# A change to a kernel

A Trainium2 kernel in raw Bass. Each change is traced through the code before it is run; then its result is given, and at the end why.

## The inputs

The reference program's inputs, by name, type and shape:

~~~text
x: float32 [32, 256, 256]
ctx_1024: float32 [32, 256, 256]
g_xattn: float32 [2]
g_ffn: float32 [2]
L0_xattn_Wq: float32 [256, 256]
L0_xattn_bq: float32 [256]
L0_xattn_Wk: float32 [256, 16]
L0_xattn_bk: float32 [16]
L0_xattn_Wv: float32 [256, 16]
L0_xattn_bv: float32 [16]
L0_xattn_Wo: float32 [256, 256]
L0_xattn_bo: float32 [256]
L0_ffn_norm1_w: float32 [256]
L0_ffn_w1: float32 [1024, 256]
L0_ffn_act_scale: float32 [1]
L0_ffn_act_bias: float32 [1]
L0_ffn_norm2_w: float32 [1024]
L0_ffn_w2: float32 [256, 1024]
L1_xattn_Wq: float32 [256, 256]
L1_xattn_Wkv: float32 [32, 256]
L1_xattn_Wc: float32 [256, 256]
L1_ffn_n1_w: float32 [256]
L1_ffn_n2_w: float32 [256]
L1_ffn_wq: float32 [256, 256]
L1_ffn_wk: float32 [256, 256]
L1_ffn_wv: float32 [256, 256]
L1_ffn_wo: float32 [256, 256]
L1_ffn_qn_w: float32 [16]
L1_ffn_kn_w: float32 [16]
L1_ffn_gate_w: float32 [4, 256]
L1_ffn_e0_up: float32 [512, 256]
L1_ffn_e0_down: float32 [256, 512]
L1_ffn_e1_w1: float32 [512, 256]
L1_ffn_e1_w2: float32 [512, 256]
L1_ffn_e1_down: float32 [256, 512]
L1_ffn_e2_l1: float32 [512, 256]
L1_ffn_e2_l2: float32 [512, 512]
L1_ffn_e2_l3: float32 [512, 512]
L1_ffn_e2_l4: float32 [256, 512]
L1_ffn_e3_down: float32 [256, 256]
L1_ffn_e3_up: float32 [512, 256]
L1_ffn_e3_out: float32 [256, 512]
~~~

## The kernel

This version passes the check below. Parts that the changes do not touch are left out, as marked.

~~~python
import concourse.bass as bass
from concourse import mybir
from contextlib import ExitStack
F32 = mybir.dt.float32
BF16 = mybir.dt.bfloat16
U32 = mybir.dt.uint32
ALU = mybir.AluOpType
ACT = mybir.ActivationFunctionType
AX = mybir.AxisListType
P = 128
B, S, D = 32, 256, 256
NT = B * S // P
H, DK = 16, 16
DC = D // P
# ... lines 15 to 17 left out
E = 4
LN_EPS, EPS_NORM, EPS_Q, EPS_RMS = 1e-5, 1e-8, 1e-5, 1.1920929e-07
RND = 12582912.0
NEG = -1e30
Q_PART = (0, 0, 0, 1, 1, 2)
K_PART = (0, 1, 2, 0, 1, 0)
KR = 16 * len(Q_PART)
def sl(i, n):
    return bass.ds(i, n)
ORDERS = {
    "A": "p0 s0 T1- s1 h h OT- h h p1 s2 h h PR- h h p2 hi s3 h h h s4 h mid v0 h h s5 h T0 s6 h NM s7 v1",
# ... lines 29 to 34 stand in the diff
        self.x_rows = a["x"].rearrange("b (t p) d -> p (b t) d", p=P)
        self.out_rows = out.rearrange("b (t p) d -> p (b t) d", p=P)
    def build(self):
        nc = self.nc
        with ExitStack() as c:
            def sb(name, shape, dt=F32):
                return c.enter_context(nc.sbuf_tensor(name, shape, dt))
            self.X = sb("x_all", [P, NT, D])
            self.ST = sb("row_stats", [P, NT, 6])
            self.MEAN = sb("mean", [P, NT])
            self.RSTD = sb("rstd", [P, NT])
            self.RRMS = sb("rrms", [P, NT])
            self.WTS = sb("wts", [P, NT, E])
# ... lines 48 to 53 stand in the diff
            self.k1_dram = nc.dram_tensor("k1_parts", (2, 3, DK, S), BF16, kind="Internal").ap()
            self.nm_dram = nc.dram_tensor("max_parts", (2, 3, 32, P), BF16, kind="Internal").ap()
            self.np_step, self.np_var, self.np_root = [c.enter_context(nc.semaphore(f"np_{name}"))
                                                       for name in ("step", "var_ready", "root_ready")]
# ... lines 58 to 68 stand in the diff
            self.experts()
    def load_phase(self):
        nc, a = self.nc, self.a
        with ExitStack() as c:
            def sem(name):
# ... lines 74 to 79 stand in the diff
            @block.sync
            def _(sp):
                for n in range(4):
                    sp.dma_start(self.X[:, n * n4:(n + 1) * n4, :], self.x_rows[:, n * n4:(n + 1) * n4, :]).then_inc(x_in[n], 16)
                sp.dma_start(G[:, 0:2], a["g_xattn"][None, :].broadcast_to((P, 2))).then_inc(gates_in, 16)
                sp.dma_start(G[:, 2:4], a["g_ffn"][None, :].broadcast_to((P, 2))).then_inc(gates_in, 16)
            @block.gpsimd
            def _(pool):
                nc.gpsimd.memset(self.IDF[:], 0.0).then_inc(ident, 1)
                nc.gpsimd.memset(self.IDB[:], 0.0).then_inc(ident, 1)
                pool.wait_ge(ident, 2)
                for m in (self.IDF, self.IDB):
                    nc.gpsimd.affine_select(out=m[:], in_=m[:], compare_op=ALU.not_equal, fill=1.0, base=0,
                                            pattern=[[-1, P]], channel_multiplier=1).then_inc(ident, 1)
                pool.wait_ge(ident, 4)
            @block.scalar
            def _(act):
                act.wait_ge(gates_in, 32)
                nc.scalar.activation(self.TG[:], G[:], ACT.Tanh).then_inc(gates, 1)
                act.wait_ge(gates, 1)
            @block.vector
            def _(dve):
                for n in range(4):
                    dve.wait_ge(x_in[n], 16)
                    with dve.Fori(n * n4 // 4, (n + 1) * n4 // 4) as j:
                        for k in range(4):
# ... lines 106 to 111 stand in the diff
            step, sq_in, sq_out = self.np_step, self.np_var, self.np_root
            n, roots_before = [self.np_steps], self.np_roots
            V = c.enter_context(nc.sbuf_tensor(f"np{tag}_v", [P, NT], F32))
            T = c.enter_context(nc.sbuf_tensor(f"np{tag}_t", [P, NT], F32))
            R = c.enter_context(nc.sbuf_tensor(f"np{tag}_r", [P, NT], F32))
            U = c.enter_context(nc.sbuf_tensor(f"np{tag}_u", [P, NT], F32))
            block = c.enter_context(nc.Block())
            st, n_roots = self.ST, 1 if rms_eps is None else 2
            v = nc.vector
            @block.vector
            def _(dve):
                def link(ins):
                    n[0] += 1
                    ins.then_inc(step, 1)
                    dve.wait_ge(step, n[0])
                def rsqrt(out, root, k):
                    v.tensor_scalar(U[:], R[:], 0.0, None, ALU.add).then_inc(sq_in, 1)
                    dve.wait_ge(sq_out, roots_before + k)
                    link(v.reciprocal(out[:], root[:]))
# ... lines 131 to 154 left out
            def _(act):
                for k in range(n_roots):
                    act.wait_ge(sq_in, roots_before + k + 1)
                    nc.scalar.activation(T[:], R[:], ACT.Sqrt).then_inc(sq_out, 1)
            self.np_steps, self.np_roots = n[0], roots_before + n_roots
    def attention(self, kind):
        nc, a = self.nc, self.a
        mha, gathered = kind == "D", kind == "C"
        L = kind.lower()
        with ExitStack() as c:
            def sb(name, shape, dt=F32):
                return c.enter_context(nc.sbuf_tensor(f"{L}_{name}", shape, dt))
            def sem(name):
                return c.enter_context(nc.semaphore(f"{L}_{name}"))
            OW = MW if mha else D
            QW = 3 * D if mha else D
            Wq = sb("wq", [P, DC, QW])
            Wo = sb("wo", [P, DC, OW])
            KVW = P + DK
            Wkv = None if mha else sb("wkv", [P, DC, KVW])
            CTX = None if mha else sb("ctx", [P, 2, DC, S])
            PB = sb("part_bias", [P, 3])
            FB = sb("free_bias", [P, D + DK])
            XN = sb("xn", [P, 2, D])
            XNT = sb("xnt", [P, DC, S])
            nk = 4 if mha else 3
            QF = sb("qf", [P, nk, S])
# ... lines 182 to 185 left out
            VH = H if mha else 1
            VW = 32
            VS = sb("v_staged", [P, 2, VH, DK])
            VP = sb("v_ones", [P, 2, 2, VH, VW])
            NM = sb("neg_max", [P, 2 * H])
            NMR = sb("neg_max_rest", [P, 2 * H])
            NMS = sb("neg_max_parts", [P, 3, 2 * H], BF16)
            NMT = sb("neg_max_t", [3 * 2 * H, 2, P], BF16)
            EX = sb("exps", [P, 8, 2, 512])
            OV = sb("o_raw", [P, 2, 512])
            REC = sb("rec", [P, 16])
            HOLD = sb("hold", [P, 1])
            POOL_HOLD = sb("pool_hold", [P, 1])
            O = sb("o", [P, 2, D])
            OT = sb("o_t", [P, DC, S])
            if gathered:
                MX = sb("mx8", [P, 2, 8])
                IX = sb("ix8", [P, 2, 8], U32)
                IXF = sb("ixf", [P, 2])
                IOTA = sb("iota", [P, S])
                OH = sb("onehot", [P, 2, S], BF16)
                OHT = sb("onehot_t", [P, 2, S])
                KVP = sb("kvp", [P, 2, KVW])
            if mha:
# ... lines 210 to 216 left out
                XR = sb("x1", [P, 2, D])
                YB = sb("y", [P, 2, D])
            W_, PVB = self.PS[:, 0, :], self.PS[:, 1, :]
# ... lines 220 to 223 left out
            w_in, consts = sem("weights_in"), sem("consts")
            ctx_in = [] if mha else [sem(f"ctx_in{n}") for n in range(2)]
            xn_ready = sem("xn_ready")
            work_full, work_free = sem("work_full"), sem("work_free")
# ... lines 228 to 231 left out
            scores_ready, scores_used = sem("scores_ready"), sem("scores_used")
            nm_step = sem("neg_max_step")
            nm_out = [sem(f"neg_max_out{n}") for n in range(2)]
            nm_in = [sem(f"neg_max_in{n}") for n in range(2)]
            st_ready, exp_ready, pv_done, ov_ready = sem("scores_t_ready"), sem("exp_ready"), sem("pv_done"), sem("o_raw_ready")
            rec_ready, stats = sem("rec_ready"), sem("stats")
            if not mha:
                kf_ready = sem("kf_ready")
            if kind != "A":
                prep_step = sem("prep_step")
            if kind == "A":
                x_biased = sem("x_plus_bias")
# ... lines 244 to 281 left out
            def at(i, d, j, n):
                m = n + d
                return i + d, j + m // 2, m % 2
# ... lines 285 to 294 left out
            def known(b, least):
                return not (isinstance(b, int) and b < least)
# ... lines 297 to 316 left out
                def ctx(b, j, n):
                    if mha:
                        return
                    if known(b, 2):
                        sp.wait_ge(parts_ready, b - 1)
                    sp.dma_start(CTX[:, n, :, :], a["ctx_t"][sl(b, 1)].rearrange("o (c p) s -> p (o c) s", p=P)).then_inc(ctx_in[n], 16)
# ... lines 323 to 388 left out
                def tail():
                    if mha:
                        y_store(B - 1)
                        sp.wait_ge(y_out, 16 * B)
# ... lines 393 to 396 left out
                def const(ins):
                    cn[0] += 1
                    ins.then_inc(consts, 1)
                    pool.wait_ge(consts, cn[0])
# ... lines 401 to 439 left out
                def prologue():
                    for b in range(2):
                        prep(b, 0, b, nth(b - 2, V_ITEM))
                def step(i, j, n):
                    if not (isinstance(i, int) and i + 2 >= B):
                        prep(*at(i, 2, j, n), nth(i, V_ITEM))
# ... lines 446 to 510 left out
                def raw_half(b, k):
                    act.wait_ge(pv_done, 2 * b + k + 1)
                    s_.activation(OV[:, k], PVB, ACT.Copy).then_inc(ov_ready, 1)
                def item(x, i):
                    if x[0] == "p":
                        prep(int(x[1]), i + 2, nth(i, x))
                    elif x == "OT-":
                        evac(nth(i, x), OT[:], W2)
# ... lines 519 to 599 left out
                def row_max(b, h):
                    dve.wait_ge(scores_ready, H * b + h + 1)
                    v.tensor_reduce(NM[:, 2 * h:2 * h + 2], sc_slot[h % 2].rearrange("p (t k) -> p t k", t=2),
                                    AX.X, ALU.max, negate=True).then_inc(scores_used, 1)
# ... lines 604 to 687 left out
                def tail():
                    for x in ("T1-", "OT-", "PR-"):
                        item(x, B, B // 2, 0)
                    dve.wait_ge(stats, 2 * B)
                steps(dve.Fori, prologue, step, tail)
            @block.tensor
            def _(pe):
# ... lines 695 to 698 left out
                def use(w):
                    if known(w, 1):
                        pe.wait_ge(work_free, w)
                def transpose_rows(src, off=0):
                    for cc in range(DC):
                        for t in range(2):
                            i = tr(W_[:, cc * S + t * P:cc * S + (t + 1) * P], src[:, t, off + cc * P:off + (cc + 1) * P], self.IDF[:])
                    i.then_inc(work_full, 1)
# ... lines 707 to 788 left out
                def values(b, n, half):
# ... lines 790 to 792 left out
                    if known(b, 1) or half:
                        pe.wait_ge(ov_ready, 2 * b + half)
# ... lines 795 to 813 left out
                def item(x, i, j, n):
# ... lines 815 to 817 left out
                    elif x in ("T0", "T1-"):
# ... lines 819 to 822 left out
                        for u in range(4):
                            t_ = tr(W_[:, u * P:(u + 1) * P], OV[:, k, u * P:(u + 1) * P], self.IDF[:])
                        t_.then_inc(work_full, 1)
# ... lines 826 to 828 left out
                    elif x == "PR-":
                        use(w)
                        for t in range(2):
                            for cc in range(DC):
                                t_ = mm(W_[:, t * OW:(t + 1) * OW], OT[:, cc, t * P:(t + 1) * P], Wo[:, cc], start=cc == 0, stop=cc == DC - 1)
                        t_.then_inc(work_full, 1)
                    elif x == "NM":
                        pe.wait_ge(nm_step, 4 * (i + 2))
                        use(w)
                        tr(WB[0:3 * 2 * H, 0:P], NMS[:].rearrange("p t u -> p (t u)"), self.IDB[:]).then_inc(work_full, 1)
                def prologue():
# ... lines 840 to 842 left out
                    pe.wait_ge(consts, N_CONST)
                    for h in range(H):
                        scores(0, 0, 0, h)
                    item("NM", -1, -1, 1)
                def step(i, j, n):
                    h = 0
                    for x in ORDER:
                        if not there(i, x):
                            continue
                        if x[0] == "s":
                            scores_t(i, j, n, int(x[1]))
                        elif x == "h":
                            scores(*at(i, 1, j, n), h)
                            h += 1
                        elif x[0] == "v":
                            values(i, n, int(x[1]))
                        elif x in ITEMS:
                            item(x, i, j, n)
                def tail():
# ... lines 862 to 867 stand in the diff
        with ExitStack() as c:
            def sb(name, shape, dt=F32):
                return c.enter_context(nc.sbuf_tensor(f"b_{name}", shape, dt))
            def sem(name):
                return c.enter_context(nc.semaphore(f"b_{name}"))
            WF = sb("w_float", [P, 2, KH1 * HID1])
            W1 = sb("w1", [P, KH1, HID1], BF16)
            W2 = sb("w2", [P, KH2, D], BF16)
            N1 = sb("n1", [P, D])
            N2 = sb("n2", [P, HID1])
            AB = sb("act_scale_bias", [P, 2])
            ONES = sb("ones", [P, P])
# ... lines 880 to 887 left out
            S1 = sb("s1", [P, 4])
# ... lines 889 to 894 left out
            S2 = sb("s2", [P, 12])
# ... lines 896 to 901 left out
            PS = self.PS
# ... lines 903 to 908 left out
            w_in, ones, sums, w_sum, w_ready = sem("w_in"), sem("ones"), sem("sums"), sem("w_sum"), sem("w_ready")
            q_ready, qt_ready, qt_evac = sem("q_ready"), sem("qt_psum"), sem("qt_sbuf")
            h_ready, r_ready, g_ready, sq_ready = sem("h_ready"), sem("relu_ready"), sem("g_ready"), sem("sum_sq_ready")
            rs_ready = sem("relu_scaled")
            ms_ready, root_ready, q2f_ready, y2_ready = sem("ms_ready"), sem("root_ready"), sem("q2_float_ready"), sem("y2_ready")
            q2_ready, q2t_ready, q2t_evac, y_ready, y_used = sem("q2_ready"), sem("q2t_psum"), sem("q2t_sbuf"), sem("y_ready"), sem("y_used")
            c1_ready, front_step, back_step, stats = sem("c1_ready"), sem("front_step"), sem("back_step"), sem("stats")
            block = c.enter_context(nc.Block())
            def steps(loop, step):
# ... lines 918 to 924 left out
            def there(t, d):
                return not isinstance(t, int) or 0 <= t + d < NT
            def known(t, least):
                return not (isinstance(t, int) and t < least)
            @block.sync
            def _(sp):
                sp.dma_start(WF[:, 0, :].rearrange("p (c h) -> p c h", c=KH1), a["B_w1"].rearrange("(c p) h -> p c h", p=P)).then_inc(w_in, 16)
                sp.dma_start(WF[:, 1, :].rearrange("p (c h) -> p c h", c=KH2), a["B_w2"].rearrange("(c p) h -> p c h", p=P)).then_inc(w_in, 16)
                sp.dma_start(N1[:], a["L0_ffn_norm1_w"][None, :].broadcast_to((P, D))).then_inc(w_in, 16)
                sp.dma_start(N2[:], a["L0_ffn_norm2_w"][None, :].broadcast_to((P, HID1))).then_inc(w_in, 16)
# ... lines 935 to 937 left out
            def _(pool):
# ... lines 939 to 1000 left out
            def _(dve):
# ... lines 1002 to 1018 left out
                NF, NB = 7, 9
# ... lines 1020 to 1170 left out
    def experts(self):
# ... lines 1172 to 1180 left out
        NBLK = sum(blocks.values())
        RING = 5
        def known(g, least):
            return not (isinstance(g, int) and g < least)
        def steps(loop, step, extra=0):
# ... lines 1186 to 1192 left out
        with ExitStack() as c:
            def sb(name, shape, dt=F32):
                return c.enter_context(nc.sbuf_tensor(f"e_{name}", shape, dt))
            def sem(name):
                return c.enter_context(nc.semaphore(f"e_{name}"))
            W = {n: sb(n, [P, chunks[n], blocks[n] * P]) for n in blocks}
            WO = {n: sb(n, [P, 4, MW]) for n, _, _ in outs}
            GW = sb("gate", [P, DC, E])
# ... lines 1201 to 1208 left out
            def norm(g, n):
                for t in range(TG_):
                    i = nc.vector.tensor_scalar(XF[:, n, t], self.X[:, sl(4 * g + t, 1), :].rearrange("p o d -> p (o d)"),
                                                self.RSTD[:, sl(4 * g + t, 1)], None, ALU.mult)
                return i
            with ExitStack() as rc:
                def rsem(name):
                    return rc.enter_context(nc.semaphore(f"r_{name}"))
# ... lines 1217 to 1254 left out
                def _(act):
                    def step(g, j, n):
                        act.wait_ge(t_ready, g + 1)
                        if known(g, 2):
                            act.wait_ge(l_ready, g - 1)
                        nc.scalar.activation(XT[:, n], tb[n], ACT.Copy).then_inc(t_evac, 1)
                    steps(act.Fori, step)
# ... lines 1262 to 1304 left out
                def step(g, j, n):
                    load(g, j, n)
                    sp.wait_ge(o_used, 16 * g + 16)
                    sp.dma_start(self.out_rows[:, sl(4 * g, 4), :], Y[:, n]).then_inc(y_out[n], 16)
# ... lines 1309 to 1443 left out
        "A_wkv": _np.concatenate([_np.tile(g["L0_xattn_Wk"], (1, rep)), g["L0_xattn_Wv"]], axis=1),
        "A_part_bias": _np.stack([g["L0_xattn_bq"][:P], g["L0_xattn_bq"][P:], _np.tile(g["L0_xattn_bk"], rep)], axis=1),
# ... lines 1446 to 1450 left out
        "C_wkv": _np.concatenate([_np.tile(g["L1_xattn_Wkv"][:DK].T, (1, rep)), g["L1_xattn_Wkv"][DK:].T], axis=1),
# ... lines 1452 to 1469 left out
~~~

## The check

Each version is built for the chip and then run in the instruction-level simulator with its race detector on. The run must end, and the outputs must be finite and agree with the reference within bounds. A version can fail by a data race, a semaphore race, a deadlock, NaN or inf, wrong values, a read of memory that it has not written, or a refusal by the build. The simulator fills memory that was never written with NaN and refuses most reads of bytes that still belong to an earlier tile.

## Change 1, to the kernel above

~~~diff
--- before.py
+++ after.py
@@ -29,6 +29,18 @@
     "C": "s0 T1- s1 p0 p1 OT- s2 h p2 h h PR- h h s3 p4 h p3 h h p5 h h hi s4 v0 h s5 h mid h s6 h h h T0 NM s7 v1",
     "D": "p0 s0 T1- s1 p1 p2 OT- s2 PR- s3 p3 h h r0 h h s4 h v0 h h T0 h s5 r1 s6 h h p4 h h p5 h hi h h mid h NM s7 v1",
 }
+PAIR_PE = {
+    "A": "v1- p0 t0 s0 s1 t1 s2 p1 t2 s3 t3 s4 T1- t4 s5 t5 s6 p2 t6 s7 t7 s8 OT- t8 s9 t9 s10 v0 t10 s11 t11 s12 PR- t12 s13 t13 s14 s15 T0 t14 t15 NM",
+    "C": "v1- p0 t0 s0 s1 t1 s2 p1 t2 s3 t3 s4 T1- p2 t4 s5 t5 s6 p4 t6 s7 t7 s8 OT- t8 s9 t9 s10 v0 p3 t10 s11 t11 s12 PR- p5 t12 s13 t13 s14 s15 T0 t14 t15 NM",
+}
+PAIR_ACT = {
+    "A": "v1- t0 p0 t1 t2 p1 t3 t4 t5 t6 p2 t7 t8 OT- t9 t10 t11 v0 t12 t13 t14 t15 NM",
+    "C": "v1- t0 p0 t1 t2 p1 t3 t4 t5 t6 p4 t7 t8 OT- t9 t10 t11 v0 p3 t12 p5 t13 t14 t15 NM",
+}
+PAIR_DVE = {
+    "A": "s0 s1 s2 s3 s4 s5 T1- s6 s7 s8 s9 p2 s10 N s11 s12 PR- s13 s14 s15 NM T0",
+    "C": "s0 s1 s2 s3 s4 s5 T1- p2 s6 s7 s8 s9 s10 N s11 s12 PR- s13 s14 p5 s15 NM T0",
+}
 class Kernel:
     def __init__(self, nc, a, out):
         self.nc, self.a, self.out = nc, a, out
@@ -48,6 +60,8 @@
             self.TG = sb("tanh_gates", [P, 4])
             self.IDF = sb("ident_f", [P, P])
             self.IDB = sb("ident_b", [P, P], BF16)
+            self.PAIR = sb("pair_mask", [P, 2])
+            self.SEL = sb("max_row_select", [P, 2, P], BF16)
             self.PS = c.enter_context(nc.psum_tensor("psum", [P, 8, 512], F32))
             self.q_dram = nc.dram_tensor("q_parts", (2, 3, DK, H, S), BF16, kind="Internal").ap()
             self.k_dram = nc.dram_tensor("k_parts", (2, 3, DK, H, S), BF16, kind="Internal").ap()
@@ -58,11 +72,11 @@
             self.np_steps, self.np_roots = 0, 0
             self.load_phase()
             self.norm_params("a", LN_EPS, None)
-            self.attention("A")
+            self.mqa("A")
             self.norm_params("b", LN_EPS, EPS_NORM)
             self.bit_ffn()
             self.norm_params("c", LN_EPS, None)
-            self.attention("C")
+            self.mqa("C")
             self.norm_params("d", LN_EPS, EPS_RMS)
             self.attention("D")
             self.norm_params("e", EPS_RMS, None, raw=True)
@@ -74,6 +88,8 @@
                 return c.enter_context(nc.semaphore("ld_" + name))
             x_in = [sem(f"x_in{n}") for n in range(4)]
             gates_in, ident, stats, gates = sem("gates_in"), sem("ident"), sem("stats"), sem("gates")
+            marks = sem("marks")
+            MARK = c.enter_context(nc.sbuf_tensor("select_column", [P, 2], F32))
             G = c.enter_context(nc.sbuf_tensor("gates_raw", [P, 4], F32))
             block = c.enter_context(nc.Block())
             n4 = NT // 4
@@ -106,6 +122,17 @@
                             nc.vector.bn_stats(self.ST[:, sl(4 * j + k, 1), :].rearrange("p o s -> p (o s)"),
                                                self.X[:, sl(4 * j + k, 1), :].rearrange("p o d -> p (o d)")).then_inc(stats, 1)
                 dve.wait_ge(stats, NT)
+                dve.wait_ge(ident, 4)
+                rows = self.IDF[:].rearrange("p (r c) -> p r c", r=4)
+                for e in range(2):
+                    nc.vector.tensor_reduce(self.PAIR[:, e:e + 1], rows[:, :, e * DK:(e + 1) * DK], AX.XY, ALU.add).then_inc(marks, 1)
+                thirds = self.IDF[:].rearrange("p (r t m) -> p r t m", r=4, m=2)
+                for m in range(2):
+                    nc.vector.tensor_reduce(MARK[:, m:m + 1], thirds[:, :, 0:3, m], AX.XY, ALU.add).then_inc(marks, 1)
+                dve.wait_ge(marks, 4)
+                for m in range(2):
+                    nc.vector.tensor_copy(self.SEL[:, m, :], MARK[:, m:m + 1].broadcast_to((P, P))).then_inc(marks, 1)
+                dve.wait_ge(marks, 6)
     def norm_params(self, tag, eps, rms_eps, raw=False):
         nc = self.nc
         with ExitStack() as c:
@@ -862,6 +889,577 @@
                     for x in ("T1-", "OT-", "PR-"):
                         item(x, B, B // 2, 0)
                 steps(pe.Fori, prologue, step, tail)
+    def mqa(self, kind):
+        nc, a = self.nc, self.a
+        gathered = kind == "C"
+        L = kind.lower()
+        with ExitStack() as c:
+            def sb(name, shape, dt=F32):
+                return c.enter_context(nc.sbuf_tensor(f"{L}_{name}", shape, dt))
+            def sem(name):
+                return c.enter_context(nc.semaphore(f"{L}_{name}"))
+            KVW = P + DK
+            Wq = sb("wq", [P, DC, D])
+            Wo = sb("wo", [P, DC, D])
+            Wkv = sb("wkv", [P, DC, KVW])
+            CTX = sb("ctx", [P, 2, DC, S])
+            PB = sb("part_bias", [P, 3])
+            FB = sb("free_bias", [P, D + DK])
+            XN = sb("xn", [P, 2, D])
+            XNT = sb("xnt", [P, DC, S])
+            QF = sb("q", [P, 2, 2, S])
+            QE = sb("q_by_parity", [P, 2, 2, 2, S])
+            KF = sb("k", [P, 2, S])
+            KT = sb("k_stationary", [P, 2, S])
+            KE = sb("k_by_parity", [P, 2, 2, S])
+            VS = sb("v_staged", [P, 2, 2, DK])
+            VP = sb("v_ones", [P, 2, 2, 32])
+            NM = sb("neg_max", [P, 2, 2, 4, 2])
+            NMR = sb("neg_max_rest", [P, 2, 2, 4, 2])
+            NMS = sb("neg_max_parts", [P, 4, P], BF16)
+            NMT = sb("neg_max_t", [P, 2, 512], BF16)
+            EX = sb("exps", [P, 16, 512])
+            OV = sb("o_raw", [P, 2, 512])
+            REC = sb("rec", [P, 16])
+            O = sb("o", [P, 2, D])
+            OT = sb("o_t", [P, DC, S])
+            POOL_HOLD = sb("pool_hold", [P, 1])
+            POOL_DUMP = sb("pool_dump", [P, 8])
+            if gathered:
+                HOLD = sb("hold", [P, 1])
+                MX = sb("mx8", [P, 2, 8])
+                IX = sb("ix8", [P, 2, 8], U32)
+                IXF = sb("ixf", [P, 2])
+                IOTA = sb("iota", [P, S])
+                OH = sb("onehot", [P, 2, S], BF16)
+                OHT = sb("onehot_t", [P, 2, S])
+                KVP = sb("kvp", [P, 2, KVW])
+            sc_bank = [self.PS[:, k, :] for k in range(3)]
+            st_bank = [self.PS[:, 3 + k, :] for k in range(3)]
+            w_bank = [self.PS[:, 6 + k, :] for k in range(2)]
+            w_bank_b = [self.PS[:, 6 + k, :].bitcast(BF16) for k in range(2)]
+            w_in, consts = sem("weights_in"), sem("consts")
+            ctx_in = [sem(f"ctx_in{n}") for n in range(2)]
+            xn_ready, kf_ready = sem("xn_ready"), sem("kf_ready")
+            full = [sem(f"work_full{k}") for k in range(2)]
+            free = [sem(f"work_free{k}") for k in range(2)]
+            ke_ready, qt_ready, vp_ready = sem("k_by_parity"), sem("q_by_parity"), sem("v_ones")
+            sc_ready, sc_used = sem("scores_ready"), sem("scores_used")
+            st_ready, exp_done = sem("scores_t_ready"), sem("exp_done")
+            nm_step, rec_ready, stats = sem("neg_max_step"), sem("rec_ready"), sem("stats")
+            if gathered:
+                prep_step = sem("prep_step")
+            else:
+                x_biased = sem("x_plus_bias")
+            NPREP = 6 if gathered else 3
+            KV_ITEM = f"p{NPREP - 1}"
+            ORDER = PAIR_PE[kind].split()
+            ITEMS = [x for x in ORDER if x[0] in "vTOPpN"]
+            FIRST, LAST = 2, B - 4
+            def there(i, x):
+                if not isinstance(i, int):
+                    return True
+                if x[-1] == "-":
+                    return 1 <= i <= B
+                if x[0] == "t" or x in ("v0", "T0"):
+                    return 0 <= i < B
+                if x[0] == "s" or x == "NM":
+                    return -1 <= i < B - 1
+                if x == "N":
+                    return -3 <= i < B - 3
+                return -2 <= i < B - 2
+            number = {}
+            for i in (-2, -1):
+                for k in range(NPREP):
+                    number[i, f"p{k}"] = len(number)
+            number[-1, "NM"] = len(number)
+            for i in range(B + 1):
+                for x in ITEMS:
+                    if there(i, x):
+                        number[i, x] = len(number)
+            NB = len(ITEMS)
+            for x in ITEMS:
+                for i in range(FIRST - 1, LAST - 2):
+                    assert number[i + 2, x] == number[i, x] + 2 * NB
+            def place(s, x):
+                i, j, n = s
+                if isinstance(i, int):
+                    return number[i, x] % 2, number[i, x] // 2
+                w = number[FIRST + n, x]
+                return w % 2, w // 2 + NB * (j - FIRST // 2)
+            def at(s, d):
+                i, j, n = s
+                return i + d, j + (n + d) // 2, (n + d) % 2
+            def filled(engine, s, x):
+                k, w = place(s, x)
+                engine.wait_ge(full[k], w + 1)
+                return k
+            def freed(engine, s, x):
+                k, w = place(s, x)
+                engine.wait_ge(free[k], w + 1)
+            def known(b, least):
+                return not (isinstance(b, int) and b < least)
+            def steps(loop, prologue, step, tail):
+                prologue()
+                for i in range(FIRST):
+                    step((i, i // 2, i % 2))
+                with loop(FIRST // 2, LAST // 2) as j:
+                    for n in range(2):
+                        step((2 * j + n, j, n))
+                for i in range(LAST, B):
+                    step((i, i // 2, i % 2))
+                tail((B, B // 2, B % 2))
+            def started(i):
+                return i, i // 2, i % 2
+            NW = 3 if gathered else 5
+            N_CONST = 6 if gathered else 5
+            block = c.enter_context(nc.Block())
+            @block.sync
+            def _(sp):
+                if gathered:
+                    sp.dma_start(Wq[:], a["C_wq"].rearrange("(c p) e -> p c e", p=P)).then_inc(w_in, 16)
+                    sp.dma_start(Wo[:], a["C_wc"].rearrange("(c p) e -> p c e", p=P)).then_inc(w_in, 16)
+                    sp.dma_start(Wkv[:], a["C_wkv"].rearrange("(c p) e -> p c e", p=P)).then_inc(w_in, 16)
+                else:
+                    sp.dma_start(Wq[:], a["L0_xattn_Wq"].rearrange("(c p) e -> p c e", p=P)).then_inc(w_in, 16)
+                    sp.dma_start(Wo[:], a["L0_xattn_Wo"].rearrange("(c p) e -> p c e", p=P)).then_inc(w_in, 16)
+                    sp.dma_start(Wkv[:], a["A_wkv"].rearrange("(c p) e -> p c e", p=P)).then_inc(w_in, 16)
+                    sp.dma_start(PB[:], a["A_part_bias"]).then_inc(w_in, 16)
+                    sp.dma_start(FB[:], a["A_free_bias"][None, :].broadcast_to((P, D + DK))).then_inc(w_in, 16)
+                def ctx(s):
+                    b, j, n = s
+                    if known(b, 2):
+                        sp.wait_ge(kf_ready, b - 1)
+                    sp.dma_start(CTX[:, n, :, :], a["ctx_t"][sl(b, 1)].rearrange("o (c p) s -> p (o c) s", p=P)).then_inc(ctx_in[n], 16)
+                def prologue():
+                    for b in range(2):
+                        ctx(started(b))
+                def step(s):
+                    if there(s[0], "p0"):
+                        ctx(at(s, 2))
+                steps(sp.Fori, prologue, step, lambda s: None)
+            @block.gpsimd
+            def _(pool):
+                g = nc.gpsimd
+                cn = [0]
+                def const(ins):
+                    cn[0] += 1
+                    ins.then_inc(consts, 1)
+                    pool.wait_ge(consts, cn[0])
+                const(g.memset(NMS[:], 0.0))
+                const(g.memset(POOL_HOLD[:], 0.0))
+                const(g.memset(VP[:], 0.0))
+                const(g.memset(VP[:, :, :, DK:DK + 1], 1.0))
+                if gathered:
+                    const(g.memset(HOLD[:], 0.0))
+                    const(g.iota(IOTA[:], [[1, S]], base=0, channel_multiplier=0, allow_small_or_imprecise_dtypes=True))
+                else:
+                    pool.wait_ge(w_in, 16 * NW)
+                    const(g.tensor_scalar(FB[:, 0:D], FB[:, 0:D], self.TG[:, 0:1], None, ALU.mult))
+                def hold(k):
+                    g.tensor_tensor(POOL_DUMP[:, k:k + 1], POOL_HOLD[:], POOL_HOLD[:], ALU.add)
+                def keys(s):
+                    b, _, n = s
+                    pool.wait_ge(kf_ready, b + 1)
+                    if known(b, 2):
+                        pool.wait_ge(sc_ready, 16 * (b - 1))
+                    hold(n)
+                    for e in range(2):
+                        g.tensor_scalar(KE[:, n, e], KF[:, n], self.PAIR[:, e:e + 1], 1.0, ALU.mult, ALU.mult).then_inc(ke_ready, 1)
+                def queries(s):
+                    b, _, n = s
+                    freed(pool, at(s, -2), "p1")
+                    if known(b, 2):
+                        pool.wait_ge(st_ready, 16 * (b - 1))
+                    hold(2 + n)
+                    for e in range(2):
+                        g.tensor_scalar(QE[:, n, :, e, :], QF[:, n], self.PAIR[:, e:e + 1], 1.0, ALU.mult, ALU.mult).then_inc(qt_ready, 1)
+                    pool.wait_ge(kf_ready, b + 1)
+                    hold(4 + n)
+                    g.tensor_copy(KT[:, n], KF[:, n]).then_inc(qt_ready, 1)
+                def ones(s):
+                    b, _, n = s
+                    freed(pool, at(s, -2), KV_ITEM)
+                    if known(b, 2):
+                        filled(pool, at(s, -1), "v1-")
+                    hold(6 + n)
+                    g.tensor_copy(VP[:, n, :, 0:DK], VS[:, n]).then_inc(vp_ready, 1)
+                def bias(s):
+                    b, _, _ = s
+                    pool.wait_ge(xn_ready, b + 1)
+                    xs = self.X[:, sl(2 * b, 2), :]
+                    g.tensor_tensor(xs, xs, FB[:, None, 0:D].broadcast_to((P, 2, D)), ALU.add).then_inc(x_biased, 1)
+                def prologue():
+                    for b in range(2):
+                        keys(started(b))
+                        if not gathered:
+                            bias(started(b))
+                    queries(started(0))
+                    ones(started(0))
+                def step(s):
+                    i = s[0]
+                    if there(i, "s0"):
+                        queries(at(s, 1))
+                        ones(at(s, 1))
+                    if there(i, "p0"):
+                        keys(at(s, 2))
+                        if not gathered:
+                            bias(at(s, 2))
+                steps(pool.Fori, prologue, step, lambda s: None)
+            @block.scalar
+            def _(act):
+                s_ = nc.scalar
+                s_.preload_act_table(ACT.Exp)
+                act.wait_ge(w_in, 16 * NW)
+                def prep(k, s):
+                    x = f"p{k}"
+                    b, _, n = at(s, 2)
+                    f = filled(act, s, x)
+                    w = w_bank[f]
+                    w2 = w.rearrange("p (m s) -> p m s", m=2)
+                    if k == 0:
+                        s_.activation(XNT[:], w2, ACT.Copy).then_inc(free[f], 1)
+                    elif k == 1:
+                        if known(b, 2):
+                            act.wait_ge(sc_ready, 16 * (b - 1))
+                            act.wait_ge(qt_ready, 3 * (b - 1))
+                        if gathered:
+                            s_.activation(QF[:, n], w2, ACT.Copy, scale=DK ** -0.5).then_inc(free[f], 1)
+                        else:
+                            s_.activation(QF[:, n, 0], w2[:, 0], ACT.Identity, bias=PB[:, 0:1])
+                            s_.activation(QF[:, n, 1], w2[:, 1], ACT.Identity, bias=PB[:, 1:2]).then_inc(free[f], 1)
+                    elif x == KV_ITEM:
+                        if known(b, 2):
+                            act.wait_ge(qt_ready, 3 * (b - 1))
+                            act.wait_ge(ke_ready, 2 * (b - 1))
+                        if gathered:
+                            s_.activation(KF[:, n], w[:, 0:S], ACT.Copy).then_inc(kf_ready, 1)
+                        else:
+                            s_.activation(KF[:, n], w[:, 0:S], ACT.Identity, bias=PB[:, 2:3]).then_inc(kf_ready, 1)
+                    elif k == 3:
+                        s_.activation(OHT[:], w_bank_b[f][:, 0:2 * S].rearrange("p (m s) -> p m s", m=2), ACT.Copy).then_inc(free[f], 1)
+                    else:
+                        s_.activation(KVP[:], w[:, 0:2 * KVW].rearrange("p (m s) -> p m s", m=2), ACT.Copy).then_inc(free[f], 1)
+                def exps(s, t):
+                    b = s[0]
+                    act.wait_ge(st_ready, 16 * b + t + 1)
+                    if t == 0 and known(b, 1):
+                        filled(act, at(s, -1), "v0")
+                    if t == 8 and known(b, 1):
+                        filled(act, s, "v1-")
+                    s_.activation(EX[:, t], st_bank[t % 3], ACT.Exp).then_inc(exp_done, 1)
+                def raw_half(s, x):
+                    i = s[0]
+                    f = filled(act, s, x)
+                    if x == "v0" and known(i, 1):
+                        filled(act, at(s, -1), "T0")
+                    if x == "v1-" and known(i, 2):
+                        filled(act, at(s, -1), "T1-")
+                    s_.activation(OV[:, int(x[1])], w_bank[f], ACT.Copy).then_inc(free[f], 1)
+                def item(x, s):
+                    if not there(s[0], x):
+                        return
+                    if x[0] == "p":
+                        prep(int(x[1]), s)
+                    elif x[0] == "t":
+                        exps(s, int(x[1:]))
+                    elif x[0] == "v":
+                        raw_half(s, x)
+                    elif x == "OT-":
+                        f = filled(act, s, x)
+                        s_.activation(OT[:], w_bank[f].rearrange("p (m s) -> p m s", m=2), ACT.Copy).then_inc(free[f], 1)
+                    elif x == "NM":
+                        f = filled(act, s, x)
+                        if known(s[0], 1):
+                            act.wait_ge(st_ready, 16 * s[0])
+                        s_.activation(NMT[:, at(s, 1)[2]], w_bank_b[f][:, 0:512], ACT.Copy).then_inc(free[f], 1)
+                def prologue():
+                    for i in (-2, -1):
+                        for k in range(NPREP):
+                            prep(k, started(i))
+                    item("NM", started(-1))
+                def step(s):
+                    for x in PAIR_ACT[kind].split():
+                        item(x, s)
+                def tail(s):
+                    item("v1-", s)
+                    item("OT-", s)
+                steps(act.Fori, prologue, step, tail)
+            @block.vector
+            def _(dve):
+                v = nc.vector
+                dve.wait_ge(w_in, 16 * NW)
+                dve.wait_ge(consts, N_CONST)
+                def norm(s):
+                    b, j, n = s
+                    if known(b, 1):
+                        filled(dve, at(s, -3), "p0")
+                    for t in range(2):
+                        i = v.tensor_scalar(XN[:, t, :], self.X[:, sl(2 * b + t, 1), :].rearrange("p o d -> p (o d)"),
+                                            self.MEAN[:, sl(2 * b + t, 1)], self.RSTD[:, sl(2 * b + t, 1)], ALU.subtract, ALU.mult)
+                    i.then_inc(xn_ready, 1)
+                def values_out(s):
+                    b, _, n = at(s, 2)
+                    dve.wait_ge(kf_ready, b + 1)
+                    if known(b, 2):
+                        dve.wait_ge(vp_ready, b - 1)
+                    f = place(s, KV_ITEM)[0]
+                    v_part = w_bank[f][:, S:S + 2 * DK].rearrange("p (c d) -> p c d", c=2)
+                    if gathered:
+                        v.tensor_copy(VS[:, n], v_part).then_inc(free[f], 1)
+                    else:
+                        v.tensor_tensor(VS[:, n], v_part, FB[:, None, D:D + DK].broadcast_to((P, 2, DK)), ALU.add).then_inc(free[f], 1)
+                def nearest(s):
+                    b = at(s, 2)[0]
+                    f = filled(dve, s, "p2")
+                    w = w_bank[f]
+                    v.tensor_copy(HOLD[:], w[:, 0:1])
+                    for t in range(2):
+                        i = v.max(MX[:, t], w[:, t * S:(t + 1) * S])
+                    i.then_inc(prep_step, 1)
+                    dve.wait_ge(prep_step, 3 * b + 1)
+                    v.tensor_copy(HOLD[:], MX[:, 0, 0:1])
+                    for t in range(2):
+                        i = v.max_index(IX[:, t], MX[:, t], w[:, t * S:(t + 1) * S])
+                    i.then_inc(free[f], 1)
+                    freed(dve, s, "p2")
+                    v.tensor_copy(IXF[:], IX[:, :, 0]).then_inc(prep_step, 1)
+                    dve.wait_ge(prep_step, 3 * b + 2)
+                    for t in range(2):
+                        i = v.tensor_scalar(OH[:, t], IOTA[:], IXF[:, t:t + 1], None, ALU.is_equal)
+                    i.then_inc(prep_step, 1)
+                def row_max(s, u):
+                    b = s[0] + 1
+                    m, t, r = u // 8, u // 4 % 2, u % 4
+                    dve.wait_ge(sc_ready, 16 * b + u + 1)
+                    v.tensor_reduce(NM[:, :, t, r, m], sc_bank[u % 3].rearrange("p (e k) -> p e k", e=2),
+                                    AX.X, ALU.max, negate=True).then_inc(sc_used, 1)
+                def neg_max(s):
+                    i = s[0]
+                    dve.wait_ge(sc_used, 16 * (i + 2))
+                    if known(i, 0):
+                        filled(dve, at(s, -1), "NM")
+                    rows = NMS[:].rearrange("p u (r c) -> p u r c", r=4)
+                    whole = NM[:].rearrange("p e t r m -> p (e t) r m")
+                    rest = NMR[:].rearrange("p e t r m -> p (e t) r m")
+                    v.tensor_copy(rows[:, :, :, 0:2], whole).then_inc(nm_step, 1)
+                    dve.wait_ge(nm_step, 4 * (i + 1) + 1)
+                    v.tensor_tensor(rest, whole, rows[:, :, :, 0:2], ALU.subtract).then_inc(nm_step, 1)
+                    dve.wait_ge(nm_step, 4 * (i + 1) + 2)
+                    v.tensor_copy(rows[:, :, :, 2:4], rest).then_inc(nm_step, 1)
+                    dve.wait_ge(nm_step, 4 * (i + 1) + 3)
+                    v.tensor_tensor(rows[:, :, :, 4:6], rest, rows[:, :, :, 2:4], ALU.subtract).then_inc(nm_step, 1)
+                def half(s, x):
+                    k = int(x[1])
+                    b = s[0] if x == "T0" else s[0] - 1
+                    f = filled(dve, s, x)
+                    pv = w_bank[f].rearrange("p (h t j e) -> p h t j e", h=2, t=2, j=4)
+                    rec = REC[:].rearrange("p (h t j) -> p h t j", h=2, t=2)
+                    v.reciprocal(rec.rearrange("p h t j -> p (h t) j"), pv.rearrange("p h t j e -> p (h t) j e")[:, :, :, DK]).then_inc(rec_ready, 1)
+                    dve.wait_ge(rec_ready, 2 * b + k + 1)
+                    if x == "T0" and known(s[0], 1):
+                        filled(dve, s, "OT-")
+                    for t in range(2):
+                        i = v.tensor_tensor(O[:, t, k * P:(k + 1) * P].rearrange("p (h j d) -> p h j d", h=2, j=4), pv[:, :, t, :, 0:DK],
+                                            rec[:, :, t, :, None].broadcast_to((P, 2, 4, DK)), ALU.mult)
+                    i.then_inc(free[f], 1)
+                def post(s):
+                    b = s[0] - 1
+                    xs = self.X[:, sl(2 * b, 2), :]
+                    f = filled(dve, s, "PR-")
+                    if not gathered:
+                        dve.wait_ge(x_biased, b + 1)
+                    gate = self.TG[:, 1:2] if gathered else self.TG[:, 0:1]
+                    v.scalar_tensor_tensor(xs, w_bank[f].rearrange("p (t d) -> p t d", t=2), gate, xs, ALU.mult, ALU.add).then_inc(free[f], 1)
+                    freed(dve, s, "PR-")
+                    for t in range(2):
+                        v.bn_stats(self.ST[:, sl(2 * b + t, 1), :].rearrange("p o s -> p (o s)"),
+                                   self.X[:, sl(2 * b + t, 1), :].rearrange("p o d -> p (o d)")).then_inc(stats, 1)
+                def item(x, s):
+                    if not there(s[0], x):
+                        return
+                    if x[0] == "s":
+                        row_max(s, int(x[1:]))
+                    elif x == "N":
+                        norm(at(s, 3))
+                    elif x == KV_ITEM:
+                        values_out(s)
+                    elif x == "p2":
+                        nearest(s)
+                    elif x[0] == "T":
+                        half(s, x)
+                    elif x == "PR-":
+                        post(s)
+                    elif x == "NM":
+                        neg_max(s)
+                def prologue():
+                    for i in (-3, -2):
+                        item("N", started(i))
+                        if gathered:
+                            item("p2", started(i + 1))
+                        item(KV_ITEM, started(i + 1))
+                    item("N", started(-1))
+                    for u in range(16):
+                        item(f"s{u}", started(-1))
+                    item("NM", started(-1))
+                def step(s):
+                    for x in PAIR_DVE[kind].split():
+                        item(x, s)
+                def tail(s):
+                    item("T1-", s)
+                    item("PR-", s)
+                    dve.wait_ge(stats, 2 * B)
+                steps(dve.Fori, prologue, step, tail)
+            @block.tensor
+            def _(pe):
+                mm, tr = nc.tensor.matmul, nc.tensor.transpose
+                pe.wait_ge(w_in, 16 * NW)
+                def use(s, x):
+                    k, w = place(s, x)
+                    if known(w, 1):
+                        pe.wait_ge(free[k], w)
+                    return k
+                def transpose_rows(w, src):
+                    for cc in range(DC):
+                        for t in range(2):
+                            i = tr(w[:, cc * S + t * P:cc * S + (t + 1) * P], src[:, t, cc * P:(cc + 1) * P], self.IDF[:])
+                    return i
+                def prep(k, s):
+                    x = f"p{k}"
+                    b, j, n = at(s, 2)
+                    if k == 0:
+                        pe.wait_ge(xn_ready, b + 1)
+                    elif k == 1:
+                        freed(pe, s, "p0")
+                    elif k == 2:
+                        pe.wait_ge(ctx_in[n], 16 * (j + 1))
+                        if gathered:
+                            freed(pe, s, "p1")
+                    elif k == 3:
+                        pe.wait_ge(prep_step, 3 * b + 3)
+                    elif k == 5:
+                        freed(pe, s, "p3")
+                        freed(pe, s, "p4")
+                    f = use(s, x)
+                    w = w_bank[f]
+                    if k == 0:
+                        i = transpose_rows(w, XN)
+                    elif k == 1:
+                        for m in range(2):
+                            for cc in range(DC):
+                                i = mm(w[:, m * S:(m + 1) * S], Wq[:, cc, m * P:(m + 1) * P], XNT[:, cc], start=cc == 0, stop=cc == DC - 1)
+                    elif not gathered:
+                        for cc in range(DC):
+                            mm(w[:, 0:S], Wkv[:, cc, 0:P], CTX[:, n, cc], start=cc == 0, stop=cc == DC - 1)
+                        for m in range(2):
+                            for cc in range(DC):
+                                i = mm(w[:, S + m * DK:S + (m + 1) * DK], CTX[:, n, cc, m * P:(m + 1) * P], Wkv[:, cc, P:P + DK], start=cc == 0, stop=cc == DC - 1)
+                    elif k == 2:
+                        for t in range(2):
+                            for cc in range(DC):
+                                i = mm(w[:, t * S:(t + 1) * S], QF[:, n, cc, t * P:(t + 1) * P], CTX[:, n, cc], start=cc == 0, stop=cc == DC - 1)
+                    elif k == 3:
+                        for m in range(2):
+                            for t in range(2):
+                                i = tr(w_bank_b[f][:, m * S + t * P:m * S + (t + 1) * P], OH[:, t, m * P:(m + 1) * P], self.IDB[:])
+                    elif k == 4:
+                        for m in range(2):
+                            for cc in range(DC):
+                                i = mm(w[:, m * KVW:(m + 1) * KVW], CTX[:, n, cc, m * P:(m + 1) * P], Wkv[:, cc], start=cc == 0, stop=cc == DC - 1)
+                    else:
+                        for m in range(2):
+                            mm(w[:, 0:S], KVP[:, m, 0:P], OHT[:, m], start=m == 0, stop=m == 1)
+                        for t in range(2):
+                            for m in range(2):
+                                i = mm(w[:, S + t * DK:S + (t + 1) * DK], OHT[:, m, t * P:(t + 1) * P], KVP[:, m, P:P + DK], start=m == 0, stop=m == 1)
+                    i.then_inc(full[f], 1)
+                def scores(s, u):
+                    b, j, n = at(s, 1)
+                    m, t, r = u // 8, u // 4 % 2, u % 4
+                    if u == 0:
+                        freed(pe, at(s, -1), "p1")
+                        pe.wait_ge(ke_ready, 2 * (b + 1))
+                    done = 16 * b + (u - 2 if u > 2 else (0, -2, -1)[u])
+                    if known(b, 1) or u > 2:
+                        pe.wait_ge(sc_used, done)
+                    rows = slice(32 * r, 32 * r + 32)
+                    mm(sc_bank[u % 3], QF[rows, n, m, t * P:(t + 1) * P], KE[rows, n].rearrange("p e k -> p (e k)"),
+                       start=True, stop=True).then_inc(sc_ready, 1)
+                def scores_t(s, u):
+                    b, j, n = s
+                    m, k, r = u // 8, u // 4 % 2, u % 4
+                    if u == 0:
+                        pe.wait_ge(qt_ready, 3 * (b + 1))
+                        freed(pe, at(s, -1), "NM")
+                    done = 16 * b + (u - 2 if u > 2 else (0, -2, -1)[u])
+                    if known(b, 1) or u > 2:
+                        pe.wait_ge(exp_done, done)
+                    rows = slice(32 * r, 32 * r + 32)
+                    mm(st_bank[u % 3], KT[rows, n, k * P:(k + 1) * P], QE[rows, n, m].rearrange("p e q -> p (e q)"),
+                       start=True, stop=True, skip_group_check=True)
+                    mm(st_bank[u % 3], self.SEL[rows, m, :], NMT[rows, n, :],
+                       start=False, stop=True, skip_group_check=True).then_inc(st_ready, 1)
+                def values(s, x):
+                    half = int(x[1])
+                    b, j, n = s if x == "v0" else at(s, -1)
+                    pe.wait_ge(vp_ready, b + 1)
+                    pe.wait_ge(exp_done, 16 * b + 8 * half + 8)
+                    f = use(s, x)
+                    for k in range(2):
+                        for r in range(4):
+                            i = mm(w_bank[f][32 * r:32 * r + 32, :], VP[:, n, k, :], EX[:, 8 * half + 4 * k + r, :], start=k == 0, stop=k == 1)
+                    i.then_inc(full[f], 1)
+                def item(x, s):
+                    if not there(s[0], x):
+                        return
+                    if x[0] == "t":
+                        scores_t(s, int(x[1:]))
+                    elif x[0] == "s":
+                        scores(s, int(x[1:]))
+                    elif x[0] == "v":
+                        values(s, x)
+                    elif x[0] == "p":
+                        prep(int(x[1]), s)
+                    elif x in ("T0", "T1-"):
+                        k = int(x[1])
+                        freed(pe, s, "v0" if x == "T0" else "v1-")
+                        f = use(s, x)
+                        for u in range(4):
+                            t_ = tr(w_bank[f][:, u * P:(u + 1) * P], OV[:, k, u * P:(u + 1) * P], self.IDF[:])
+                        t_.then_inc(full[f], 1)
+                    elif x == "OT-":
+                        freed(pe, at(s, -1), "T0")
+                        freed(pe, s, "T1-")
+                        f = use(s, x)
+                        transpose_rows(w_bank[f], O).then_inc(full[f], 1)
+                    elif x == "PR-":
+                        freed(pe, s, "OT-")
+                        f = use(s, x)
+                        for t in range(2):
+                            for cc in range(DC):
+                                t_ = mm(w_bank[f][:, t * D:(t + 1) * D], OT[:, cc, t * P:(t + 1) * P], Wo[:, cc], start=cc == 0, stop=cc == DC - 1)
+                        t_.then_inc(full[f], 1)
+                    elif x == "NM":
+                        pe.wait_ge(nm_step, 4 * (s[0] + 2))
+                        f = use(s, x)
+                        for u in range(4):
+                            t_ = tr(w_bank_b[f][:, u * P:(u + 1) * P], NMS[:, u, :], self.IDB[:])
+                        t_.then_inc(full[f], 1)
+                def prologue():
+                    for i in (-2, -1):
+                        for k in range(NPREP):
+                            prep(k, started(i))
+                    pe.wait_ge(consts, N_CONST)
+                    for u in range(16):
+                        item(f"s{u}", started(-1))
+                    item("NM", started(-1))
+                def step(s):
+                    for x in ORDER:
+                        item(x, s)
+                def tail(s):
+                    for x in ("v1-", "T1-", "OT-", "PR-"):
+                        item(x, s)
+                steps(pe.Fori, prologue, step, tail)
     def bit_ffn(self):
         nc, a = self.nc, self.a
         KH1, KH2 = DC, HID1 // P
~~~

### Trace

1. Hunks in order.
 - Order tables `PAIR_PE`, `PAIR_ACT`, `PAIR_DVE` for "A" and "C".
 - New SBUF tensors `PAIR` [P,2] and `SEL` [P,2,P] in bf16.
 - Calls `attention("A")` and `attention("C")` become `mqa`; "D" keeps the old path.
 - `load_phase` gains semaphore `marks`, tensor `MARK`, and Vector code building `PAIR` and `SEL`.
 - New `mqa`: PSUM banks 0-2 for scores, 3-5 for transposed scores, 6-7 as work banks with `full[k]`/`free[k]`; q/k parity masking on GpSimd, 16 score tiles per batch, two value halves, output assembly in `O`.

2. Masks. `dve.wait_ge(ident, 4)` precedes the reads of `IDF`. `rows` splits 128 columns as r=4, c=32, so `PAIR[p,e]` is 1 when p%32 lies in [16e, 16e+16). `thirds` is r=4, t=16, m=2, so `MARK[p,m]` is 1 at p = 32r+2t+m with t<3. `marks` reaches 4 before the copies and 6 after them. The masks are written before use.

3. Numbering of work items. For A, `ITEMS` are v1-, p0, p1, T1-, p2, OT-, v0, PR-, T0, NM, so NB=10; for C there are 13. Two iterations add 2·NB, so the bank stays and w grows by NB per j, as `place` computes from `FIRST + n`. The loop covers i=2..27; edges use the integer table. At i=1, `raw_half` skips T1- of i=0, which does not exist (`known(i, 2)`). Each item has one `full` increment. One `free` follows: p0, p1, v, OT- and NM on Scalar; T, PR- and the KV item on Vector; C's p2 on Vector via `max_index`; p3 and p4 on Scalar. The counts close.

4. Is a shared bank touched by two engines at once? On the KV item Scalar reads w[:, 0:S] and increments `kf_ready`; Vector's `values_out` begins with `dve.wait_ge(kf_ready, b + 1)`, then frees the bank. Ordered. In `values`, four outputs at partitions 32r lie in different quadrants of one bank, and the Trainium skill's PSUM page says groups in different quadrants are independent, so `start=k == 0` clears only its own quadrant. In `scores_t`, u and u+1 are different row tiles but different banks; u+3 returns to the bank only after `exp_done` of u.

5. Buffer reuse and progress, middle trip i=10.
 - Scalar p1 writes QF for b=12 after `sc_ready` 176 and `qt_ready` 33, that is batch 10's scores and queries. Scores of 10 were issued in step 9 and queries(10) ran in GpSimd's step 9: no cycle.
 - KF for 12 adds `ke_ready` 22, keys(10) done.
 - keys(12) needs `sc_ready` 176.
 - queries(11) needs `st_ready` 160, batch 9.
 - ones(11) needs `filled` v1- of i=10, the values of batch 9, first in the PE step.
 - EX tiles 0-7 wait for v0 of i=9, tiles 8-15 for v1- of i=10.
 - NMT[(11)%2] waits `st_ready` 160.
 - Vector's NM waits `sc_used` 192, equal to 16·12, and the previous NM fill before overwriting NMS.

 First trip: Vector's norm(1) waits p0 of -2, which PE issues after `xn_ready` 1. Last: the tail's v1- at s=32 needs `exp_done` 512, which equals 16·32. PE's T0 precedes t14, and neither depends on Vector's NM beyond in-order work. Nothing here blocks.

6. Transposed score layout. `NM[:, :, t, r, m]` has e first; `NMS[p, e*2+t, 32r+2·part+m]` holds three bf16 pieces over a zeroed tile (`memset(NMS[:], 0.0)`). Transposed, NMT has row 32r+2·part+m and column e*256+t*128+q. QE's moving columns are e*256+s with s=t*128+q. `SEL[rows, m, :]` picks rows 32r+m, +2 and +4. The subtraction matches its score column.

7. C's gather. `prep_step` rises three per batch: max, IXF, OH. PE waits 3b+3 for p3. `OHT` is rewritten only after p3 fills, and PE issues p3 after the preceding p5, matmuls completing in order. Closed. The score scale for A lies, if anywhere, in weight preparation that is left out; nothing is concluded from it.

8. Head order, from input to output.
 - Q: `mm(w[:, m * S:(m + 1) * S], Wq[:, cc, m * P:(m + 1) * P], ...)` puts feature 128m+p on partition p. With DK=16 that is head 8m + p//16.
 - Row tile r holds partitions 32r..32r+31, so parity e selects head 8m+2r+e. `PAIR` (step 2) agrees.
 - EX tile 8m+4k+r has columns (e, q), and `values` writes tile r to partitions 32r..32r+31 of its half's bank.
 - The transpose of column chunk u = 2e+t gives w[:, u*128 + 32r + d].
 - `half` reads it as `"p (h t j e) -> p h t j e"`, h=2, t=2, j=4: there h is parity and j is r. Denominator column DK=16 is the ones column, and `rec` uses the same (h t j).

9. Where does `half` put head 8k+2j+h in `O`? The destination is `O[:, t, k * P:(k + 1) * P].rearrange("p (h j d) -> p h j d", h=2, j=4)`, address 128k + 64h + 16j + d. The feature order of Q requires 128k + 16(2j+h) + d. By hand with k=0:
 - (h,j)=(0,0): column 0, wanted 0.
 - (0,1), head 2: column 16, wanted 32.
 - (1,0), head 1: column 64, wanted 16.
 - (1,3), head 7: column 112, wanted 112.

 Only the first and last head of each half land in their own place; the six between are permuted.

10. Does anything downstream undo the permutation? `transpose_rows(w_bank[f], O)` keeps column order as rows of OT, and PR- multiplies OT[:, cc] by `Wo[:, cc]`. Wo comes from `a["L0_xattn_Wo"]` with `"(c p) e -> p c e"`, in row order, and Wq from `a["L0_xattn_Wq"]` likewise; the part bias is `bq[:P]`, `bq[P:]` in plain order. No printed line permutes either, and the diff changes no weight preparation. For C, `C_wq` and `C_wc` go in by the same plain rearrange. So six of eight heads per half meet the wrong rows of Wo. The values stay finite and fully written, since the shape [P,2,4,16] covers all 128 columns.

11. Could the error be invisible? Heads share V, so it shrinks only where heads attend alike, and `TG` scales it in `post`. With distinct queries per head the outputs differ, the error enters X, and A's is followed by a quantised FFN. The gate values and bounds are not printed.

12. Weighing. Banks, counts, reuse and progress close on the printed waits. The head order in `half` is wrong on every schedule and in both `mqa` calls. The forecast is a run that ends cleanly with finite outputs outside the bounds.

Verdict before the run: it gives wrong values (chance of passing: 6 in 100).

### Result

The version failed with a data race.

~~~text
PsumBankConflict: PSUM bank conflict (core 0): Activation READ(psum) and the earlier DVE READ(psum) both use PSUM bank 6, partitions 0-31, and nothing orders them: the earlier instruction is DVE instruction #2638 and engine Activation is only synchronized with DVE instructions through #2635.
Prior Instruction I-5269 : DVE Max out=[dt.float32@c_mx8_set+8:[[16, 128], [1, 8]]] in=[dt.float32@psum_set+3328:[[4096, 128], [1, 256]]]  update:S[c_prep_step]++1
Current Instruction I-4670 : ACT Activation wait:S[c_work_full0]>=2 out=[dt.float32@c_kvp_set:[[288, 128], [1, 288]]] in=[dt.float32@psum_set+3072:[[4096, 128], [1, 288]], 0, 1, 0] func=ActivationFunctionType.Copy  update:S[c_work_free0]++1
~~~

## Trying a fix

Activation I-4670 reads bank 6 after `c_work_full0` >= 2 and writes `c_kvp`, the `else` copy of Scalar's `prep`. In kind C the prologue numbers p0 0, p2 2 and p4 4: fill 2 of bank 6 is p2, whereas p4 waits for 3. Scalar's added prologue calls `prep(k, started(i))` for every k, so k == 2 falls into that `else`. It reads beside DVE I-5269, the `Max` in `nearest`, and adds a second `free[0]` increment for one fill. `PAIR_ACT["C"]` names no p2. The repair has to leave p2 to Vector alone; skipping the prologue call does that, while a wait would keep the extra increment. Separately, steps 9 and 10 show that `half` writes heads parity-first although `Wo` is read head by head; its destination must be `(j h d)`.

~~~diff
--- before.py
+++ after.py
@@ -1177,5 +1177,6 @@
                     for i in (-2, -1):
                         for k in range(NPREP):
-                            prep(k, started(i))
+                            if not (gathered and k == 2):
+                                prep(k, started(i))
                     item("NM", started(-1))
                 def step(s):
@@ -1261,5 +1262,5 @@
                         filled(dve, s, "OT-")
                     for t in range(2):
-                        i = v.tensor_tensor(O[:, t, k * P:(k + 1) * P].rearrange("p (h j d) -> p h j d", h=2, j=4), pv[:, :, t, :, 0:DK],
+                        i = v.tensor_tensor(O[:, t, k * P:(k + 1) * P].rearrange("p (j h d) -> p h j d", h=2, j=4), pv[:, :, t, :, 0:DK],
                                             rec[:, :, t, :, None].broadcast_to((P, 2, 4, DK)), ALU.mult)
                     i.then_inc(free[f], 1)
~~~

With p2 skipped, each fill of bank 6 in C's prologue has one reader engine and one `free[0]` increment, so PE's p4 waits for `max_index`. Kind A keeps its p2, which is its key/value item. The new `O` pattern covers the same 128 columns, at 32j + 16h + d, the order that `Wo` expects. No tile or wait is added. The risk is a later fault in C that the race hid, or weight preparation that is not printed. Chance of passing: 77 in 100.

The patched version gave wrong values.

~~~text
output 0 (32, 256, 256): relative error 2.397e-01 (under 2e-2 is asked for); farthest at (20, 111, 165): -14.282062530517578 for 76.80278015136719
~~~

### A second try, on top of the first

The run shows the p2 race gone and the first try's second edit in doubt. The message gives a relative error of 2.397e-01, against 2e-2, and no instruction. Recounted, each half of `pv` holds parity h, then t, then row tile j. The change stored it at 64h + 16j + d, and the first try moved it to 32j + 16h + d. That move presumed `Wo` in plain head order, but much of the weight preparation is left out. Masks, `SEL`, value tiles, softmax denominators, gather and counts show no other slip on the printed lines. So the likely cause is that the prepared rows of `Wo` and `C_wc` already follow the parity-first order, and the edit broke it. A repair has to restore that destination and keep p2 off Scalar.

~~~diff
--- before.py
+++ after.py
@@ -1262,5 +1262,5 @@
                         filled(dve, s, "OT-")
                     for t in range(2):
-                        i = v.tensor_tensor(O[:, t, k * P:(k + 1) * P].rearrange("p (j h d) -> p h j d", h=2, j=4), pv[:, :, t, :, 0:DK],
+                        i = v.tensor_tensor(O[:, t, k * P:(k + 1) * P].rearrange("p (h j d) -> p h j d", h=2, j=4), pv[:, :, t, :, 0:DK],
                                             rec[:, :, t, :, None].broadcast_to((P, 2, 4, DK)), ALU.mult)
                     i.then_inc(free[f], 1)
~~~

The store returns to the change's own order, while the prologue repair stays, so no count, wait or byte total moves and the race should stay closed. The values agree only if the left-out preparation orders the rows of `Wo` and `C_wc` parity-first. If those rows are in plain order, the error stays, and a second value fault, such as A's score scale, also exists. That makes this near an even bet. Chance of passing: 42 in 100.

The patched version passed the check.

The run confirms the p2 repair and the restored destination; the patched version was not run on a chip. It cures the fault, adds no order and gives up nothing. The first try's "its destination must be `(j h d)`" is false: the two runs differ in that line alone, and only `(h j d)` passes. That `Wo` and `C_wc` come prepared parity-first stays a guess at left-out lines.

## Why change 1 failed

The deciding rule is in the message and the Trainium skill's PSUM page: two engines on one bank and quadrant collide, reads against reads included. Before the change this access did not exist; within the change, only A's use of the same loop is right, because there p2 is `KV_ITEM`, which Scalar does read.

A chip would be harmed where the two reads overlap in time, by error 1004 and wrong data. The extra `free[0]` also lets the count for p4 (number 4, `free[0]` ≥ 3) be reached before Scalar has copied p4, so PE's p5, guarded by `freed(pe, s, "p4")`, may read `KVP` early; not run.

The wrong values came from the first try's own edit of `O`. The rule there is that the column order of `O` has to be the row order of the output weights as they reach the kernel, and the lines that would fix that order are partly left out.

The trace in hindsight. Step 3 went wrong. It says "One `free` follows" and lists "C's p2 on Vector via `max_index`" without running Scalar's prologue; p2 has two frees there, one from each engine. Step 4 asked about two engines on one bank, but between Scalar and Vector tested only the KV item. Taking k from 0 to 5 through Scalar's `prep` with `gathered` true shows k=2 reaching the `KVP` branch. Steps 5 and 7 checked trips and `prep_step` without this call. Step 3's "The counts close" and step 12's "Banks, counts, reuse and progress close on the printed waits" are false for the same reason.

Steps 10 and 12, resting on step 9's address arithmetic, forecast wrong values from head order. The addresses hold on the printed lines, but the patched version keeps that order and passes, while the plain head order gave wrong values. So the order is visible to the check, and step 10's "six of eight heads per half meet the wrong rows of Wo" and step 12's "wrong on every schedule" are false. Step 11 took the error for granted: its "the error enters X" is false of the change's own order. Step 10 inferred plain row order from "No printed line permutes either", although part of the weight preparation is left out; the first try took that inference over. What makes the order right is still not shown.

To carry over. When per-item work moves to another engine in one variant, run each engine's prologue over every item number: a trailing `else` can evacuate and free a bank that another engine owns. Count the increments of `free` per item from the calls, not from the tables. An order that rests on left-out weight preparation is not shown to be wrong by the printed lines.
